# A change to a kernel

A Trainium2 kernel in Tile. Each change is traced through the code before it is run; then its result is given, and at the end why.

## The kernel

This version passes the check below. Parts that the changes do not touch are left out, as marked.

~~~python
from contextlib import ExitStack
import concourse.bass as bass
import concourse.tile as tile
from concourse import mybir
from concourse.masks import make_identity
from concourse._compat import with_exitstack
F32 = mybir.dt.float32
I32 = mybir.dt.int32
AF = mybir.ActivationFunctionType
ALU = mybir.AluOpType
AX = mybir.AxisListType
P = 128
D = 256
KC = D // P
NB = 16
GB = 4
# ... lines 17 to 38 stand in the diff
            out=x, in_=a["x"][g * GB:(g + 1) * GB].rearrange("b p d -> p b d")
        )
        return x
    def load_w(pool, name, *parts):
        w = pool.tile([P, 2048], F32, tag=pool.name, name=name)
        views, at = [], 0
        for part in parts:
            p_, r, c = part.shape
            v = w[:, at:at + r * c].rearrange("p (r c) -> p r c", r=r)
# ... lines 48 to 69 stand in the diff
    nc.gpsimd.memset(ones, 1.0)
    mhalf = cp.tile([P, GB], F32, tag="mhalf", name="mhalf")
    nc.gpsimd.memset(mhalf, -0.5)
    def keep_where(t, pattern, base, mult, fill):
        nc.gpsimd.affine_select(
            out=t, in_=t, pattern=pattern, compare_op=ALU.is_ge,
            fill=fill, base=base, channel_multiplier=mult,
        )
    def mask(name, fill, width):
        t = cp.tile([P, P], F32, tag=name, name=name)
        nc.gpsimd.memset(t, 3.0e38)
        if width is None:
            keep_where(t, [[-1, P]], 0, 1, fill)
        else:
            keep_where(t, [[-1, P]], width, 1, fill)
            keep_where(t, [[1, P]], width, -1, fill)
# ... lines 86 to 95 stand in the diff
    nc.gpsimd.memset(hm, 1.0)
    keep_where(hm, [[-16, 8]], 0, 1, 0.0)
    keep_where(hm, [[16, 8]], 15, -1, 0.0)
    nc.vector.tensor_tensor(hm4, hm[:, 0:4], hm[:, 4:8], ALU.add)
    nc.vector.tensor_reduce(even, hm.rearrange("p (r k) -> p k r", k=2), AX.X, ALU.add)
    order = cp.tile([P, GB, 16], F32, tag="order", name="order")
    nc.gpsimd.iota(
# ... lines 103 to 122 stand in the diff
    bp1 = spread("L1_attn_bproj")
    bq1 = const("bq1", [P, KC], a["L1_xattn_bq"])
    bk1 = const("bk1", [P, KC], a["L1_xattn_bk"])
    bv1 = spread("L1_xattn_bv")
    bo1 = spread("L1_xattn_bo")
    gw = const("gw", [P, KC, 8], a["L1_ffn_gate_w"])
    gb = spread("L1_ffn_gate_b")
# ... lines 130 to 148 stand in the diff
                nc.scalar.copy(xT[:, c, :], pt)
        return xT
    class Norm:
        def __init__(self, x):
            self.x = x
            self.mv = sp.tile([P, GB, 2], F32, tag="mv", name="mv")
        def bias(self, row):
# ... lines 156 to 162 stand in the diff
            else:
# ... lines 164 to 172 stand in the diff
            rstd = sp.tile([P, GB], F32, tag="rstd", name="rstd")
            nc.gpsimd.tensor_tensor(rstd, ve, mhalf, ALU.pow)
            for b in range(GB):
                nc.vector.tensor_scalar(
                    self.x[:, b, :], self.x[:, b, :],
                    self.mv[:, b, 0:1], rstd[:, b:b + 1], ALU.subtract, ALU.mult,
# ... lines 179 to 395 stand in the diff
        for c in range(KC):
            pq = bank("H")
            project(pq, w, slice(c * P, (c + 1) * P), xT)
            if bias is None:
                nc.vector.tensor_scalar(qT[:, c, :], pq, 0.25, None, ALU.mult)
            else:
                nc.vector.tensor_scalar(
                    qT[:, c, :], pq, bias[:, c:c + 1], 0.25, ALU.add, ALU.mult
                )
# ... lines 405 to 476 stand in the diff
        it = p2.tile([P, GB, P], I32, tag="it", name="it", bufs=1)
        nc.sync.dma_start(
            out=it, in_=a["itok_BxS2xS_0_7"][g * GB:(g + 1) * GB].rearrange("b k s -> k b s")
        )
# ... lines 481 to 503 stand in the diff
                nc.sync.dma_start(
                    out=held[4 * q + r:4 * q + r + 1, :], in_=sums[32 * r:32 * r + 1, :]
                )
            yield 1.0
        gates_of[g] = held
    def ensemble0(x, xT, g):
        gates = {}
        w_exp0 = {}
        def hidden(i):
            e, c = divmod(i, 4)
            if c == 0:
                w_exp0[e] = load_expert0(e)
                gates[e] = p2.tile([P, T], F32, tag="sg", name="gt")
                nc.sync.dma_start(
                    out=gates[e], in_=gates_of[g][e:e + 1, :].to_broadcast([P, T])
                )
            ph = bank("H")
            project(ph, w_exp0[e][0], slice(c * P, (c + 1) * P), xT)
            hT = p3.tile([P, T], F32, tag="hT", name="hT")
            nc.vector.scalar_tensor_tensor(
# ... lines 524 to 530 stand in the diff
        norm.done()
    def small(tag, n=16):
        return p2.tile([P, GB, n], F32, tag=tag, name=tag)
    def narrow(tag):
        return p2.tile([P, GB], F32, tag=tag, name=tag)
    def wide(t, n):
        return t.unsqueeze(2).to_broadcast([P, GB, n])
    def route(xT):
# ... lines 539 to 545 stand in the diff
        nm = narrow("r_nm")
        nc.vector.tensor_reduce(nm, pl, AX.X, ALU.max, negate=True)
        pr = small("r_p")
        nc.vector.tensor_tensor(pr, pl, wide(nm, 16), ALU.add)
        nc.scalar.activation(pr, pr, AF.Exp)
        tot = narrow("r_t")
        nc.vector.tensor_reduce(tot, pr, AX.X, ALU.add)
        nc.vector.reciprocal(tot, tot)
        nc.vector.tensor_tensor(pr, pr, wide(tot, 16), ALU.mult)
        def best(p, k):
            m = narrow(f"r_m{k}")
            nc.vector.tensor_reduce(m, p, AX.X, ALU.max)
            at = small(f"r_at{k}")
            nc.vector.tensor_tensor(at, p, wide(m, 16), ALU.is_equal)
            nc.vector.tensor_tensor(at, at, order, ALU.mult)
            first = narrow(f"r_f{k}")
            nc.vector.tensor_reduce(first, at, AX.X, ALU.min)
            one = small(f"r_o{k}")
            nc.vector.tensor_tensor(one, at, wide(first, 16), ALU.is_equal)
            return m, one
        m1, o1 = best(pr, 1)
        rest = small("r_rest")
        nc.vector.scalar_tensor_tensor(
            out=rest, in0=o1, scalar=-2.0, in1=pr, op0=ALU.mult, op1=ALU.add
        )
        m2, o2 = best(rest, 2)
        den = narrow("r_den")
        nc.vector.tensor_tensor(den, m1, m2, ALU.add)
        nc.vector.tensor_scalar(den, den, 1e-9, None, ALU.add)
        nc.vector.reciprocal(den, den)
        for m, o in ((m1, o1), (m2, o2)):
            nc.vector.tensor_tensor(m, m, den, ALU.mult)
# ... lines 578 to 587 stand in the diff
        nc.sync.dma_start(out=held, in_=comb)
# ... lines 589 to 613 stand in the diff
                    )
# ... lines 615 to 623 stand in the diff
        norm.done()
    def gate1(xT):
# ... lines 626 to 632 stand in the diff
        yield 0.9
        lo = small("g_l", 8)
        nc.vector.tensor_tensor(lo, pl, gb.unsqueeze(1).to_broadcast([P, GB, 8]), ALU.add)
        sq = small("g_s", 8)
        nc.vector.tensor_tensor(sq, lo, lo, ALU.mult)
        ms = narrow("g_ms")
        nc.vector.tensor_reduce(ms, sq, AX.X, ALU.add)
        nc.vector.tensor_scalar(ms, ms, 0.125, EPS_RMS, ALU.mult, ALU.add)
        rs = narrow("g_rs")
        nc.gpsimd.tensor_tensor(rs, ms, mhalf, ALU.pow)
        nc.vector.tensor_tensor(lo, lo, wide(rs, 8), ALU.mult)
        nc.vector.tensor_tensor(
            lo, lo, rms.unsqueeze(1).to_broadcast([P, GB, 8]), ALU.mult
        )
        nm = narrow("g_nm")
        nc.vector.tensor_reduce(nm, lo, AX.X, ALU.max, negate=True)
        nc.vector.tensor_tensor(lo, lo, wide(nm, 8), ALU.add)
        nc.scalar.activation(lo, lo, AF.Exp, scale=2.0)
        g = p2.tile([P, GB], F32, tag="g_g", name="g_g", bufs=4)
        nc.vector.tensor_reduce(g, lo, AX.X, ALU.add)
        nc.vector.reciprocal(g, g)
        den = narrow("g_d")
        nc.vector.tensor_scalar(den, g, 1e-6, None, ALU.add)
        nc.vector.reciprocal(den, den)
        nc.vector.tensor_tensor(g, g, den, ALU.mult)
        return g
    def experts1(x, xT, ng):
        w_exp1 = {}
        def hidden(i):
            e, c = divmod(i, 4)
            if c == 0:
                w_exp1[e] = load_expert1(e)
            ph = bank("H")
            project(ph, w_exp1[e][0], slice(c * P, (c + 1) * P), xT)
            hT = p3.tile([P, T], F32, tag="hT", name="hT")
            nc.scalar.activation(hT, ph, AF.Gelu, bias=b1[:, i:i + 1])
            return hT
        norm = Norm(x)
        for b in range(GB):
            nc.vector.scalar_tensor_tensor(
# ... lines 673 to 704 stand in the diff
        elif number == 3:
            yield from attention1(x, xT)
        elif number == 4:
            yield from cross1(x, xT, g)
        else:
            yield from experts1(x, xT, extra[g])
            nc.sync.dma_start(
# ... lines 712 to 761 stand in the diff
    def chunks(w):
        *lead, k, n = w.shape
        w = w.reshape(*lead, k // P, P, n)
        return np.swapaxes(w, -3, -2)
    def heads(w):
        return np.transpose(w, (1, 0, 2)).reshape(w.shape[1], -1)
    o = {k: v[k] for k in ("x", "ctx_512", "itok_BxS2xS_0_7")}
    for k in ("W_Q", "W_K", "W_V"):
        o[f"L0_attn_{k}"] = chunks(heads(v[f"L0_attn_{k}"]))
    o["L0_attn_W_O"] = chunks(v["L0_attn_W_O"].reshape(-1, D))
    for k in ("b_Q", "b_K"):
        o[f"L0_attn_{k}"] = v[f"L0_attn_{k}"].reshape(8, P).T
    o["L0_attn_b_V"] = v["L0_attn_b_V"].reshape(1, -1)
    o["L0_attn_b_O"] = v["L0_attn_b_O"].reshape(1, -1)
# ... lines 776 to 778 left out
    for k in ("wg_r", "wu_r", "wg_s", "wu_s"):
        o[f"L0_ffn_{k}"] = chunks(heads(v[f"L0_ffn_{k}"]))
    for k in ("wd_r", "wd_s"):
        o[f"L0_ffn_{k}"] = chunks(v[f"L0_ffn_{k}"].reshape(-1, D))
    o["L1_attn_Wqkv"] = chunks(v["L1_attn_Wqkv"])
    o["L1_attn_Wproj"] = chunks(v["L1_attn_Wproj"])
# ... lines 785 to 787 left out
    o["L1_xattn_Wo"] = chunks(v["L1_xattn_Wo"])
# ... lines 789 to 800 left out
def kernel(**inputs):
# ... lines 802 to 804 left out
    arrays, args = {}, {}
    for name, t in _layouts(inputs).items():
        arrays[f"in_{name}"] = t
        args[name] = nc.dram_tensor(
# ... lines 809 to 815 left out
~~~

## The check

Each version is built for the chip and then run in the instruction-level simulator with its race detector on. The run must end, and the outputs must be finite and agree with the reference within bounds. A version can fail by a data race, a semaphore race, a deadlock, NaN or inf, wrong values, a read of memory that it has not written, or a refusal by the build. The simulator fills memory that was never written with NaN and refuses most reads of bytes that still belong to an earlier tile. Tile gives a tile its slot at its first write; tiles of one tag take their slots in the order in which the code first writes them, while other ready work may be reordered; a deadlock over slots is found when the kernel is built.

## Change 1, to the kernel above

~~~diff
--- before.py
+++ after.py
@@ -17,22 +17,28 @@
 NG = NB // GB
 T = GB * P
 NH = 16
-LAG = 2
 EPS = 1e-5
 EPS_RMS = 2.0 ** -23
 @with_exitstack
 def kernel_body(ctx: ExitStack, tc: tile.TileContext, a: dict, out: bass.AP):
     nc = tc.nc
     cp = ctx.enter_context(tc.tile_pool(name="const", bufs=1))
-    wp = ctx.enter_context(tc.tile_pool(name="weights", bufs=3))
+    wp = ctx.enter_context(tc.tile_pool(name="dense", bufs=3))
+    ap = ctx.enter_context(tc.tile_pool(name="attn", bufs=3))
     xp = ctx.enter_context(tc.tile_pool(name="acts", bufs=NG))
     p2 = ctx.enter_context(tc.tile_pool(name="p2", bufs=2))
     p3 = ctx.enter_context(tc.tile_pool(name="p3", bufs=3))
-    dp = ctx.enter_context(tc.tile_pool(name="dram", bufs=2, space=bass.MemoryType.DRAM))
+    p4 = ctx.enter_context(tc.tile_pool(name="p4", bufs=4))
+    dp = ctx.enter_context(tc.tile_pool(name="dram", bufs=NG, space=bass.MemoryType.DRAM))
     sp = ctx.enter_context(tc.tile_pool(name="small", bufs=4))
     ps = ctx.enter_context(tc.tile_pool(name="psum", bufs=2, space=bass.MemoryType.PSUM))
     def bank(tag):
         return ps.tile([P, T], F32, tag=tag, name=f"ps{tag}")
+    def mm(*args, **kw):
+        return tc.keep_in_program_order(nc.tensor.matmul(*args, **kw))
+    def transpose(out_, in_):
+        n = in_.shape[0]
+        return tc.keep_in_program_order(nc.tensor.transpose(out_, in_, ident[:n, :n]))
     def load_x(g):
         x = xp.tile([P, GB, D], F32, tag="x", name="x")
         nc.sync.dma_start(
@@ -48,22 +54,28 @@
             nc.sync.dma_start(out=v, in_=part)
             views.append(v)
             at += r * c
-        return views if len(views) > 1 else views[0]
-    first = ExitStack()
-    f1 = first.enter_context(tc.tile_pool(name="first1", bufs=4))
-    f3 = first.enter_context(tc.tile_pool(name="first3", bufs=1))
-    fz = first.enter_context(tc.tile_pool(name="firstz", bufs=4))
-    f2 = first.enter_context(tc.tile_pool(name="first2", bufs=2))
-    xs = [load_x(0)]
-    wq0 = load_w(f1, "wq0", a["L0_attn_W_Q"])
-    wk0 = load_w(f1, "wk0", a["L0_attn_W_K"])
-    wv0 = load_w(f1, "wv0", a["L0_attn_W_V"])
-    xs += [load_x(g) for g in range(1, NG)]
-    wo0 = load_w(f1, "wo0", a["L0_attn_W_O"])
+        return views
+    def load_quad(j):
+        cols = slice(j * D, (j + 1) * D)
+        return load_w(
+            ap, f"wquad{j}", a["L0_attn_W_Q"][:, :, cols], a["L0_attn_W_K"][:, :, cols],
+            a["L0_attn_W_V"][:, :, cols], a["L0_attn_W_O"][:, 2 * j:2 * j + 2, :],
+        )
     def load_expert0(e):
         return load_w(wp, f"we0_{e}", a["L0_xattn_proj_in"][e], a["L0_xattn_proj_out"][e])
     def load_expert1(e):
         return load_w(wp, f"we1_{e}", a["L1_ffn_w1"][e], a["L1_ffn_w2"][e])
+    def load_experts(t):
+        if t == 0:
+            return load_w(wp, "ws", a["L0_ffn_wg_s"], a["L0_ffn_wu_s"], a["L0_ffn_wd_s"])
+        cols = slice((t - 1) * D, t * D)
+        return load_w(
+            wp, f"wr{t}", a["L0_ffn_wg_r"][:, :, cols], a["L0_ffn_wu_r"][:, :, cols],
+            a["L0_ffn_wd_r"][:, 2 * t - 2:2 * t, :],
+        )
+    xs = [load_x(0)]
+    first_quad = load_quad(0)
+    xs += [load_x(g) for g in range(1, NG)]
     ident = cp.tile([P, P], F32, tag="ident", name="ident")
     make_identity(nc, ident)
     ones = cp.tile([P, P], F32, tag="ones", name="ones")
@@ -86,10 +98,6 @@
         return t
     causal = mask("causal", -100000.0, None)
     band = mask("band", -1000000000.0, 8)
-    half = cp.tile([P, 2], F32, tag="half", name="half")
-    nc.gpsimd.memset(half, 1.0)
-    keep_where(half, [[-64, 2]], 0, 1, 0.0)
-    keep_where(half, [[64, 2]], 63, -1, 0.0)
     hm = cp.tile([P, 8], F32, tag="hm", name="hm")
     hm4 = cp.tile([P, 4], F32, tag="hm4", name="hm4")
     even = cp.tile([P, 2], F32, tag="even", name="even")
@@ -103,20 +111,17 @@
         order, pattern=[[0, GB], [1, 16]], base=-16, channel_multiplier=0,
         allow_small_or_imprecise_dtypes=True,
     )
-    def const(name, shape, src, pool=None):
-        t = (pool or cp).tile(shape, F32, tag=name, name=name)
+    def const(name, shape, src):
+        t = cp.tile(shape, F32, tag=name, name=name)
         nc.gpsimd.dma_start(out=t, in_=src)
         return t
-    def spread(name, pool=None):
+    def spread(name):
         n = a[name].shape[1]
-        return const("b_" + name, [P, n], a[name].to_broadcast([P, n]), pool)
+        return const("b_" + name, [P, n], a[name].to_broadcast([P, n]))
     bq0 = const("bq0", [P, 8], a["L0_attn_b_Q"])
     bk0 = const("bk0", [P, 8], a["L0_attn_b_K"])
-    bk0h = cp.tile([P, 2, 8], F32, tag="bk0h", name="bk0h")
-    for h in range(2):
-        nc.vector.tensor_scalar(bk0h[:, h, :], bk0, half[:, h:h + 1], None, ALU.mult)
-    bv0 = spread("L0_attn_b_V", f3)
-    bo0 = spread("L0_attn_b_O", f3)
+    bv0 = spread("L0_attn_b_V")
+    bo0 = spread("L0_attn_b_O")
     ctxs = cp.tile([P, NB, P], F32, tag="ctx", name="ctx")
     nc.gpsimd.dma_start(out=ctxs, in_=a["ctx_512"].rearrange("b k s -> k b s"))
     rw = const("rw", [P, KC, 16], a["L0_ffn_router_w"])
@@ -130,19 +135,53 @@
     rms = spread("L1_ffn_rms_w")
     b1 = const("b1", [P, 32], a["L1_ffn_b1"])
     b2 = const("b2", [8, D], a["L1_ffn_b2"])
-    b2sum = cp.tile([P, D], F32, tag="b2sum", name="b2sum")
-    pb = bank("H")[:, :D]
-    nc.tensor.matmul(pb, lhsT=ones[0:8, :], rhs=b2, start=True, stop=True)
-    nc.vector.tensor_copy(b2sum, pb)
+    UNTIL = "until"
+    class Stream:
+        def __init__(self, gen):
+            self.gen, self.at, self.can, self.share, self.over = gen, 0.0, None, 0.0, False
+    class Weaver:
+        def __init__(self):
+            self.now = 0.0
+            self.short = []
+        def piece(self, t):
+            t.can = None
+            try:
+                got = next(t.gen)
+            except StopIteration:
+                t.over = True
+                return 0.0
+            if callable(got):
+                t.can = got
+            elif isinstance(got, tuple):
+                t.at = got[1]
+            else:
+                self.now += got
+                return got
+            return 0.0
+        def weave(self, main, side=None, us=(1.0, 1.0)):
+            main.share = 0.0
+            if side is not None:
+                side.share = 0.0
+            while not main.over:
+                mains = [t for t in (main, side) if t is not None and not t.over]
+                free = [t for t in self.short + mains if t.can is None or t.can()]
+                assert free, "nothing can go on"
+                ready = [t for t in free if t.at <= self.now]
+                if ready:
+                    t = min(ready, key=lambda t: (t in mains, t.share))
+                else:
+                    t = min(free, key=lambda t: t.at)
+                t.share += self.piece(t) / us[t is side]
+                if t.over and t in self.short:
+                    self.short.remove(t)
+    weaver = Weaver()
     def transposed(x, xT=None):
         if xT is None:
             xT = xp.tile([P, KC, T], F32, tag="xT", name="xT")
         for c in range(KC):
             pt = bank("H")
             for b in range(GB):
-                nc.tensor.transpose(
-                    pt[:, b * P:(b + 1) * P], x[:, b, c * P:(c + 1) * P], ident
-                )
+                transpose(pt[:, b * P:(b + 1) * P], x[:, b, c * P:(c + 1) * P])
             if c == 0:
                 nc.vector.tensor_copy(xT[:, c, :], pt)
             else:
@@ -156,7 +195,7 @@
             nc.gpsimd.tensor_tensor(
                 self.x, self.x, row.unsqueeze(1).to_broadcast([P, GB, D]), ALU.add
             )
-        def add(self, b, y, scale=None):
+        def add(self, b, y, scale=None, last=True):
             r = self.x[:, b, :]
             if scale is None:
                 nc.vector.tensor_tensor(r, y, r, ALU.add)
@@ -164,9 +203,10 @@
                 nc.vector.scalar_tensor_tensor(
                     out=r, in0=y, scalar=scale, in1=r, op0=ALU.mult, op1=ALU.add
                 )
-            st = sp.tile([P, 6], F32, tag="st", name="st")
-            nc.vector.bn_stats(st, r)
-            nc.vector.bn_aggr(self.mv[:, b, :], st)
+            if last:
+                st = sp.tile([P, 6], F32, tag="st", name="st")
+                nc.vector.bn_stats(st, r)
+                nc.vector.bn_aggr(self.mv[:, b, :], st)
         def done(self):
             ve = sp.tile([P, GB], F32, tag="ve", name="ve")
             nc.vector.tensor_scalar(ve, self.mv[:, :, 1], EPS, None, ALU.add)
@@ -179,217 +219,212 @@
                 )
     def project(pt, w, cols, xT):
         for c in range(KC):
-            nc.tensor.matmul(
-                pt, lhsT=w[:, c, cols], rhs=xT[:, c, :], start=c == 0, stop=c == KC - 1
-            )
-    def softmax(s, mask):
-        if mask is not None:
-            sm = p3.tile([P, 4, P], F32, tag="s", name="sm")
-            nc.vector.tensor_tensor(sm, s, mask.unsqueeze(1).to_broadcast([P, 4, P]), ALU.min)
-            s = sm
-        nmax = sp.tile([P, 4], F32, tag="nmax", name="nmax")
-        nc.vector.tensor_reduce(nmax, s, AX.X, ALU.max, negate=True)
-        e = p3.tile([P, 4, P], F32, tag="p", name="e", bufs=4)
-        total = sp.tile([P, 4], F32, tag="total", name="total")
-        for h in range(4):
+            mm(pt, lhsT=w[:, c, cols], rhs=xT[:, c, :], start=c == 0, stop=c == KC - 1)
+    def values(xT, w, k, evict):
+        v = p3.tile([P, GB, D], F32, tag="v", name="v")
+        for b in range(0, GB, 2):
+            pv = bank("H").rearrange("p (b f) -> p b f", b=2)
+            for i in range(2):
+                for c in range(k):
+                    mm(
+                        pv[:, i, :], lhsT=xT[:, c, (b + i) * P:(b + i + 1) * P],
+                        rhs=w[:, c, :], start=c == 0, stop=c == k - 1,
+                    )
+            evict(v[:, b:b + 2, :], pv)
+            yield 0.86 * k
+        return v
+    def softmax(s, seen):
+        n = 2 * s.shape[2]
+        if seen is not None:
+            sm = p2.tile([P, n, P], F32, tag="s", name="sm")
+            nc.vector.tensor_tensor(
+                sm.rearrange("p (s h) k -> p s h k", s=2), s,
+                seen.unsqueeze(1).unsqueeze(1).to_broadcast([P, 2, n // 2, P]), ALU.min,
+            )
+        nmax = sp.tile([P, n], F32, tag="nmax", name="nmax")
+        if seen is not None:
+            nc.vector.tensor_reduce(nmax, sm, AX.X, ALU.max, negate=True)
+        else:
+            nc.vector.tensor_reduce(
+                nmax.rearrange("p (s h) -> p s h", s=2), s, AX.X, ALU.max, negate=True
+            )
+        e = p3.tile([P, n, P], F32, tag="p", name="e")
+        total = sp.tile([P, n], F32, tag="total", name="total")
+        for h in range(n):
             nc.scalar.activation(
-                e[:, h, :], s[:, h, :], AF.Exp, bias=nmax[:, h:h + 1],
-                accum_out=total[:, h:h + 1],
-            )
-        inv = sp.tile([P, 4], F32, tag="inv", name="inv")
+                e[:, h, :], sm[:, h, :] if seen is not None else s[:, h // (n // 2), h % (n // 2), :],
+                AF.Exp, bias=nmax[:, h:h + 1], accum_out=total[:, h:h + 1],
+            )
+        inv = sp.tile([P, n], F32, tag="inv", name="inv")
         nc.vector.reciprocal(inv, total)
-        nc.gpsimd.tensor_tensor(e, e, inv.unsqueeze(2).to_broadcast([P, 4, P]), ALU.mult)
+        nc.gpsimd.tensor_tensor(e, e, inv.unsqueeze(2).to_broadcast([P, n, P]), ALU.mult)
         return e
     def weights_T(e):
         pt = bank("O").rearrange("p (h q) -> p h q", h=4)
         for h in range(4):
-            nc.tensor.transpose(pt[:, h, :], e[:, h, :], ident)
-        eT = p3.tile([P, 4, P], F32, tag="pt", name="eT", bufs=4)
+            transpose(pt[:, h, :], e[:, h, :])
+        eT = p4.tile([P, 4, P], F32, tag="pt", name="eT")
         nc.scalar.copy(eT, pt)
         return eT
-    def together(first, *steps):
-        for step in steps:
-            tc.add_manual_dep(
-                first.ins, step.ins.name,
-                mybir.DependencyInfo(mybir.DependencyClass.Sync, mybir.DependencyReason.DATA),
-                reason="together",
-            )
-    GAP = "gap"
-    class Stream:
-        def __init__(self, gen, us):
-            self.gen, self.us, self.done, self.at, self.can = gen, us, 0.0, 0.0, None
-    class Weaver:
-        def __init__(self):
-            self.now = 0.0
-            self.short = []
-        def piece(self, t):
-            t.can = None
-            try:
-                got = next(t.gen)
-            except StopIteration:
-                return False
-            if callable(got):
-                t.can = got
-            elif isinstance(got, tuple):
-                t.at = self.now + got[1]
-            else:
-                self.now += got
-                t.done += got
-            return True
-        def weave(self, *streams):
-            live = list(streams)
-            while live:
-                free = [t for t in self.short + live if t.can is None or t.can()]
-                assert free, "nothing can go on"
-                ready = [t for t in free if t.at <= self.now]
-                if ready:
-                    t = min(ready, key=lambda t: (t in live, t.done / t.us))
-                else:
-                    t = min(free, key=lambda t: t.at)
-                if not self.piece(t):
-                    (live if t in live else self.short).remove(t)
-    def pipelined(first, second, units, lag=LAG):
-        ahead = []
-        for u in units:
-            ahead.append((u, (yield from first(u))))
-            if len(ahead) > lag:
-                u0, got = ahead.pop(0)
-                yield from second(u0, got)
-        for u0, got in ahead:
-            yield from second(u0, got)
-    def attention0(x, xT, tag):
+    def attention0(x, xT, g):
         norm = Norm(x)
         norm.bias(bo0)
-        qkv = {}
-        zT = [None] * 4
+        heads = {}
         def project_quad(j):
+            wq, wk, wv, wo = first_quad if g == 0 and j == 0 else load_quad(j)
             qT = p2.tile([P, 2, T], F32, tag="qT", name="qT")
-            kT = f2.tile([P, 2, 2, T], F32, tag="kT", name="kT")
-            v = p2.tile([P, GB, D], F32, tag="v", name="v")
+            kT = p2.tile([P, 2, T], F32, tag="kT", name="kT")
             for i in range(2):
                 c = 2 * j + i
-                cols = slice(c * P, (c + 1) * P)
+                cols = slice(i * P, (i + 1) * P)
                 pq = bank("H")
-                project(pq, wq0, cols, xT)
+                project(pq, wq, cols, xT)
                 nc.vector.tensor_scalar(
                     qT[:, i, :], pq, bq0[:, c:c + 1], 0.125, ALU.add, ALU.mult
                 )
                 pk = bank("H")
-                project(pk, wk0, cols, xT)
-                for h in range(2):
-                    nc.scalar.activation(
-                        kT[:, i, h, :], pk, AF.Identity,
-                        bias=bk0h[:, h, c:c + 1], scale=half[:, h:h + 1],
+                project(pk, wk, cols, xT)
+                nc.scalar.activation(kT[:, i, :], pk, AF.Identity, bias=bk0[:, c:c + 1])
+                yield 3.44
+            def with_bias(v, pv):
+                nc.vector.tensor_tensor(
+                    v, pv, bv0[:, j * D:(j + 1) * D].unsqueeze(1).to_broadcast([P, 2, D]),
+                    ALU.add,
+                )
+            v = yield from values(xT, wv, KC, with_bias)
+            heads[j] = qT, kT, v, wo
+        def scores(j, b):
+            qT, kT, _, _ = heads[j]
+            at = slice(b * P, (b + 1) * P)
+            s = ps.tile([P, 2, T], F32, tag="S", name="psS", bufs=1)[:, :, :D].rearrange(
+                "p s (i k) -> p s i k", i=2
+            )
+            for i in range(2):
+                for k in range(2):
+                    rows = slice(64 * k, 64 * k + 64)
+                    mm(
+                        s[:, k, i, :], lhsT=qT[rows, i, at], rhs=kT[rows, i, at],
+                        start=True, stop=True,
                     )
-                yield 3.44
-            cols = slice(j * D, (j + 1) * D)
-            for b in range(0, GB, 2):
-                pv = bank("H").rearrange("p (b f) -> p b f", b=2)
+            return softmax(s, causal)
+        def output(j, b, zT):
+            po = bank("H")[:, :D]
+            for i in range(2):
+                mm(po, lhsT=zT[:, i, :], rhs=heads[j][3][:, i, :], start=i == 0, stop=i == 1)
+            norm.add(b, po, last=j == 3)
+        yield from project_quad(0)
+        units = [(j, b) for j in range(4) for b in range(GB)]
+        e, eT, zT, at = {}, {}, {}, {}
+        for n in range(len(units) + 5):
+            if n < 16:
+                j, b = units[n]
+                e[n] = scores(j, b)
+                at["e", n] = weaver.now + 9.0
+                yield 0.6
+            m = n - 2
+            if m in e:
+                yield UNTIL, at["e", m]
+                eT[m] = weights_T(e.pop(m))
+                at["t", m] = weaver.now + 2.5
+                yield 0.5
+            m = n - 5
+            if m in zT:
+                yield UNTIL, at["z", m]
+                output(*units[m], zT.pop(m))
+                yield 0.86
+            m = n - 4
+            if m in eT:
+                j, b = units[m]
+                yield UNTIL, at["t", m]
+                pz = bank("O")[:, :D].rearrange("p (c q) -> p c q", c=2)
+                got = eT.pop(m)
                 for i in range(2):
-                    for c in range(KC):
-                        nc.tensor.matmul(
-                            pv[:, i, :], lhsT=xT[:, c, (b + i) * P:(b + i + 1) * P],
-                            rhs=wv0[:, c, cols], start=c == 0, stop=c == KC - 1,
+                    for k in range(2):
+                        h = 2 * i + k
+                        mm(
+                            pz[64 * k:64 * k + 64, i, :],
+                            lhsT=heads[j][2][:, b, 64 * h:64 * h + 64], rhs=got[:, 2 * k + i, :],
+                            start=True, stop=True,
                         )
-                nc.vector.tensor_tensor(
-                    v[:, b:b + 2, :], pv,
-                    bv0[:, cols].unsqueeze(1).to_broadcast([P, 2, D]), ALU.add,
-                )
-                yield 1.72
-            qkv[j] = qT, kT, v
-        def scores(u):
-            j, b = u
-            if b == 0:
-                yield from project_quad(j)
-            qT, kT, _ = qkv[j]
-            s = bank("S").rearrange("p (h k) -> p h k", h=4)
-            at = slice(b * P, (b + 1) * P)
-            for i in range(2):
-                nc.tensor.matmul(
-                    s[:, 2 * i:2 * i + 2, :], lhsT=qT[:, i, at], rhs=kT[:, i, :, at],
-                    start=True, stop=True,
-                )
-            got = softmax(s, causal)
-            yield 0.86
-            return got
-        def values(u, e):
-            j, b = u
-            eT = weights_T(e)
-            yield 0.5
-            pz = bank(tag)[:, :D].rearrange("p (c q) -> p c q", c=2)
-            for h in range(4):
-                nc.tensor.matmul(
-                    pz[64 * (h % 2):64 * (h % 2) + 64, h // 2, :],
-                    lhsT=qkv[j][2][:, b, 64 * h:64 * h + 64], rhs=eT[:, h, :],
-                    start=True, stop=True,
-                )
-            if b == 0:
-                zT[j] = fz.tile([P, 2, T], F32, tag="zT", name="zT")
-            nc.scalar.copy(zT[j][:, :, b * P:(b + 1) * P], pz)
-            yield 0.5
-            if j == 3:
-                po = bank("H")[:, :D]
-                for c in range(8):
-                    nc.tensor.matmul(
-                        po, lhsT=zT[c // 2][:, c % 2, b * P:(b + 1) * P], rhs=wo0[:, c, :],
-                        start=c == 0, stop=c == 7,
-                    )
-                norm.add(b, po)
-                yield 3.5
-        yield from pipelined(scores, values, [(j, b) for j in range(4) for b in range(GB)])
+                zT[m] = p3.tile([P, 2, P], F32, tag="z", name="zT")
+                nc.scalar.copy(zT[m], pz)
+                at["z", m] = weaver.now + 2.5
+                yield 0.6
+            if n < 12:
+                j, b = units[n]
+                if b == 0:
+                    ahead = project_quad(j + 1)
+                yield next(ahead)
+                if b == 3:
+                    assert next(ahead, None) is None
+        assert not e and not eT and not zT
         norm.done()
-    def attention16(x, qT, kT, v, wo, bo, mask):
+    def attention16(x, qT, kT, v, wo, bo, seen):
         norm = Norm(x)
         norm.bias(bo)
-        zs = {}
-        def scores(u):
-            b, c = u
+        def scores(b, c):
             at = slice(b * P, (b + 1) * P)
-            kb = later["kb"].tile([P, 4, P], F32, tag="kb", name="kb")
+            kb = p2.tile([P, 4, P], F32, tag="kb", name="kb")
             nc.gpsimd.tensor_tensor(
                 kb, kT[:, c, at].unsqueeze(1).to_broadcast([P, 4, P]),
                 hm4.unsqueeze(2).to_broadcast([P, 4, P]), ALU.mult,
             )
-            got = [bank("S") for _ in range(2)]
-            for k, s in enumerate(got):
+            yield UNTIL, weaver.now + 2.0
+            s = ps.tile([P, 2, T], F32, tag="S", name="psS", bufs=1)
+            for k in range(2):
                 rows = slice(64 * k, 64 * k + 64)
-                nc.tensor.matmul(
-                    s, lhsT=qT[rows, c, at], rhs=kb[rows].rearrange("p h k -> p (h k)"),
+                mm(
+                    s[:, k, :], lhsT=qT[rows, c, at], rhs=kb[rows].rearrange("p h k -> p (h k)"),
                     start=True, stop=True,
                 )
-            got = [softmax(s.rearrange("p (h k) -> p h k", h=4), mask) for s in got]
-            yield 0.9
-            return got
-        def values(u, got):
-            b, c = u
-            eT = [weights_T(e) for e in got]
-            yield 1.0
+            return softmax(s.rearrange("p s (h k) -> p s h k", h=4), seen)
+        def weigh(b, c, eT):
             pz = bank("O")[:, :D].rearrange("p (k q) -> p k q", k=2)
             for r in range(4):
                 rows = slice(32 * r, 32 * r + 32)
-                nc.tensor.matmul(
+                mm(
                     pz[rows], lhsT=v[:, b, c * P + 32 * r:c * P + 32 * r + 32],
                     rhs=eT[r // 2][:, 2 * (r % 2):2 * (r % 2) + 2, :],
                     start=True, stop=True,
                 )
             if c == 0:
-                zs[b] = p2.tile([P, 2, P], F32, tag="z", name="zT16")
+                zT[b] = p3.tile([P, 2, P], F32, tag="z", name="zT16")
             half_z = p2.tile([P, P], F32, tag="hz", name="hz")
             nc.scalar.activation(half_z, pz[:, 0, :], AF.Copy, scale=even[:, 0:1])
             nc.vector.scalar_tensor_tensor(
-                out=zs[b][:, c, :], in0=pz[:, 1, :], scalar=even[:, 1:2], in1=half_z,
+                out=zT[b][:, c, :], in0=pz[:, 1, :], scalar=even[:, 1:2], in1=half_z,
                 op0=ALU.mult, op1=ALU.add,
             )
-            yield 0.5
-            if c == 1:
-                po = bank("H")[:, :D]
-                for k in range(KC):
-                    nc.tensor.matmul(
-                        po, lhsT=zs[b][:, k, :], rhs=wo[:, k, :], start=k == 0, stop=k == KC - 1
-                    )
-                norm.add(b, po)
-                yield 0.9
-        yield from pipelined(scores, values, [(b, c) for b in range(GB) for c in range(2)], 1)
+        def output(b):
+            po = bank("H")[:, :D]
+            for k in range(KC):
+                mm(po, lhsT=zT[b][:, k, :], rhs=wo[:, k, :], start=k == 0, stop=k == KC - 1)
+            norm.add(b, po)
+        units = [(b, c) for b in range(GB) for c in range(2)]
+        e, eT, zT, at = {}, {}, {}, {}
+        for n in range(len(units) + 4):
+            if n < 8:
+                e[n] = yield from scores(*units[n])
+                at["e", n] = weaver.now + 14.0
+                yield 1.06
+            m = n - 1
+            if m in e:
+                yield UNTIL, at["e", m]
+                got = e.pop(m)
+                eT[m] = [weights_T(got[:, 4 * k:4 * k + 4, :]) for k in range(2)]
+                at["t", m] = weaver.now + 3.5
+                yield 1.0
+            m = n - 3
+            if ("z", m) in at and units[m][1] == 1:
+                yield UNTIL, at["z", m]
+                output(units[m][0])
+                yield 0.86
+            m = n - 2
+            if m in eT:
+                yield UNTIL, at["t", m]
+                weigh(*units[m], eT.pop(m))
+                at["z", m] = weaver.now + 3.0
+                yield 0.63
         norm.done()
     def queries16(xT, w, bias):
         qT = p2.tile([P, KC, T], F32, tag="qT", name="qT")
@@ -405,72 +440,54 @@
             yield 1.72
         return qT
     def attention1(x, xT):
-        wqkv, wo = w_attn1
+        wqkv, wo = load_w(ap, "wa1", a["L1_attn_Wqkv"], a["L1_attn_Wproj"])
         qT = yield from queries16(xT, wqkv, None)
-        kT = later["p2"].tile([P, KC, T], F32, tag="kT16", name="kT")
+        kT = p2.tile([P, KC, T], F32, tag="kT", name="kT")
         for c in range(KC):
             pk = bank("H")
             project(pk, wqkv, slice(D + c * P, D + (c + 1) * P), xT)
             nc.scalar.copy(kT[:, c, :], pk)
             yield 1.72
-        v = p2.tile([P, GB, D], F32, tag="v", name="v")
-        for b in range(0, GB, 2):
-            pv = bank("H").rearrange("p (b f) -> p b f", b=2)
-            for i in range(2):
-                for c in range(KC):
-                    nc.tensor.matmul(
-                        pv[:, i, :], lhsT=xT[:, c, (b + i) * P:(b + i + 1) * P],
-                        rhs=wqkv[:, c, 2 * D:3 * D], start=c == 0, stop=c == KC - 1,
-                    )
-            nc.scalar.copy(v[:, b:b + 2, :], pv)
-            yield 1.72
+        v = yield from values(xT, wqkv[:, :, 2 * D:3 * D], KC, nc.scalar.copy)
         yield from attention16(x, qT, kT, v, wo, bp1, band)
     def cross1(x, xT, g):
-        wq, wk, wv, wo = w_cross1
-        qT = yield from queries16(xT, wq, bq1)
+        wq, wk, wv, wo = load_w(
+            ap, "wx1", a["L1_xattn_Wq"], a["L1_xattn_Wk"], a["L1_xattn_Wv"], a["L1_xattn_Wo"]
+        )
         pc = bank("H")
         for b in range(GB):
-            nc.tensor.transpose(pc[:, b * P:(b + 1) * P], ctxs[:, g * GB + b, :], ident)
-        cT = p3.tile([P, T], F32, tag="s", name="cT")
-        nc.vector.tensor_copy(cT, pc)
-        kT = later["p2"].tile([P, KC, T], F32, tag="kT16", name="kT")
+            transpose(pc[:, b * P:(b + 1) * P], ctxs[:, g * GB + b, :])
+        cT = p2.tile([P, 1, T], F32, tag="s", name="cT")
+        nc.vector.tensor_copy(cT[:, 0, :], pc)
+        yield 0.5
+        qT = yield from queries16(xT, wq, bq1)
+        kT = p2.tile([P, KC, T], F32, tag="kT", name="kT")
         for c in range(KC):
             pk = bank("H")
-            nc.tensor.matmul(
-                pk, lhsT=wk[:, 0, c * P:(c + 1) * P], rhs=cT, start=True, stop=True
-            )
+            mm(pk, lhsT=wk[:, 0, c * P:(c + 1) * P], rhs=cT[:, 0, :], start=True, stop=True)
             nc.scalar.activation(kT[:, c, :], pk, AF.Identity, bias=bk1[:, c:c + 1])
             yield 0.86
-        v = p2.tile([P, GB, D], F32, tag="v", name="v")
-        for b in range(0, GB, 2):
-            pv = bank("H").rearrange("p (b f) -> p b f", b=2)
-            for i in range(2):
-                nc.tensor.matmul(
-                    pv[:, i, :], lhsT=cT[:, (b + i) * P:(b + i + 1) * P], rhs=wv[:, 0, :],
-                    start=True, stop=True,
-                )
+        def with_bias(v, pv):
             nc.vector.tensor_tensor(
-                v[:, b:b + 2, :], pv, bv1.unsqueeze(1).to_broadcast([P, 2, D]), ALU.add
-            )
-            yield 0.86
+                v, pv, bv1.unsqueeze(1).to_broadcast([P, 2, D]), ALU.add
+            )
+        v = yield from values(cT, wv, 1, with_bias)
         yield from attention16(x, qT, kT, v, wo, bo1, None)
     def accumulate(hidden, down, n, us):
         sums = [bank("M").rearrange("p (b d) -> p b d", b=2) for _ in range(2)]
         acc = [sums[b // 2][:, b % 2, :] for b in range(GB)]
         held = hidden(0)
-        yield 1.72
+        yield us
         for i in range(n):
             ahead = hidden(i + 1) if i + 1 < n else None
+            yield us
             for b in range(GB):
-                got = nc.tensor.matmul(
+                mm(
                     acc[b], lhsT=held[:, b * P:(b + 1) * P], rhs=down(i),
-                    start=i == 0 and b % 2 == 0, stop=i == n - 1,
-                    skip_group_check=True,
-                )
-                if i == 0:
-                    tc.keep_in_program_order(got)
+                    start=i == 0 and b % 2 == 0, stop=i == n - 1, skip_group_check=True,
+                )
             held = ahead
-            yield us
+            yield 1.72
         return acc
     gates_of = {}
     def gates0(g):
@@ -481,23 +498,21 @@
         cx = ctxs[:, g * GB:(g + 1) * GB, :].rearrange("p b s -> p (b s)")
         held = dp.tile([8, T], F32, tag="gates", name="gatesd", bufs=NG)
         for q in range(2):
-            chose, steps = [], []
+            chose = []
             for r in range(4):
-                t = p3.tile([P, T], F32, tag="cw", name="chose", bufs=4)
-                steps.append(nc.vector.scalar_tensor_tensor(
+                t = p4.tile([P, T], F32, tag="cw", name="chose")
+                nc.vector.scalar_tensor_tensor(
                     out=t, in0=it.rearrange("p b s -> p (b s)"), scalar=float(4 * q + r), in1=cx,
                     op0=ALU.is_equal, op1=ALU.mult,
-                ))
+                )
                 chose.append(t)
-            yield GAP, 3.5
+            yield UNTIL, weaver.now + 3.5
             pg = bank("H")
             for r in range(4):
-                step = nc.tensor.matmul(
+                mm(
                     pg[32 * r:32 * r + 32, :], lhsT=ones[:, :32], rhs=chose[r],
                     start=True, stop=True,
                 )
-                if r == 0:
-                    together(step, steps[-1])
             sums = p3.tile([P, T], F32, tag="hT", name="sums")
             nc.scalar.copy(sums, pg)
             for r in range(4):
@@ -524,7 +539,7 @@
                 out=hT, in0=ph, scalar=0.0, in1=gates[e], op0=ALU.max, op1=ALU.mult
             )
             return hT
-        acc = yield from accumulate(hidden, lambda i: w_exp0[i // 4][1][:, i % 4, :], 32, 3.44)
+        acc = yield from accumulate(hidden, lambda i: w_exp0[i // 4][1][:, i % 4, :], 32, 1.72)
         norm = Norm(x)
         for b in range(GB):
             norm.add(b, acc[b])
@@ -539,7 +554,7 @@
         pl = bank("H")[:, :GB * 16].rearrange("p (b e) -> p b e", b=GB)
         for b in range(GB):
             for c in range(KC):
-                nc.tensor.matmul(
+                mm(
                     pl[:, b, :], lhsT=xT[:, c, b * P:(b + 1) * P], rhs=rw[:, c, :],
                     start=c == 0, stop=c == KC - 1,
                 )
@@ -578,10 +593,10 @@
             nc.vector.tensor_tensor(o, o, wide(m, 16), ALU.mult)
         nc.vector.tensor_tensor(o1, o1, o2, ALU.add)
         yield 0.9
-        yield GAP, 9.0
+        yield UNTIL, weaver.now + 9.0
         pt = bank("H")[0:16, :]
         for b in range(GB):
-            nc.tensor.transpose(pt[:, b * P:(b + 1) * P], o1[:, b, :], ident)
+            transpose(pt[:, b * P:(b + 1) * P], o1[:, b, :])
         comb = p3.tile([16, T], F32, tag="hT", name="comb")
         nc.vector.tensor_copy(comb, pt)
         held = dp.tile([16, T], F32, tag="comb", name="combd", bufs=4)
@@ -589,25 +604,25 @@
         yield 0.5
         return held
     def experts0(x, xT, comb):
-        wgr, wur, wdr = w_ffn0
-        wgs, wus, wds = w_shared0
+        w = {}
         def hidden(i):
-            shared = i < 2
-            j = i if shared else i - 2
-            cols = slice(j * P, (j + 1) * P)
+            t = i // 2
+            if i % 2 == 0:
+                w[t] = load_experts(t)
+            cols = slice((i % 2) * P, (i % 2 + 1) * P)
             pg = bank("H")
-            project(pg, wgs if shared else wgr, cols, xT)
+            project(pg, w[t][0], cols, xT)
             pu = bank("H")
-            project(pu, wus if shared else wur, cols, xT)
+            project(pu, w[t][1], cols, xT)
             sg = p2.tile([P, T], F32, tag="sg", name="sg")
             nc.scalar.activation(sg, pg, AF.Silu)
             hT = p3.tile([P, T], F32, tag="hT", name="hT")
-            if shared:
+            if t == 0:
                 nc.vector.tensor_tensor(hT, sg, pu, ALU.mult)
             else:
-                cw = p3.tile([P, T], F32, tag="cw", name="cw", bufs=4)
+                cw = p4.tile([P, T], F32, tag="cw", name="cw")
                 for k in range(2):
-                    e = 2 * j + k
+                    e = 2 * i - 4 + k
                     nc.sync.dma_start(
                         out=cw[k * 64:(k + 1) * 64, :],
                         in_=comb[e:e + 1, :].to_broadcast([64, T]),
@@ -615,9 +630,7 @@
                 nc.vector.tensor_tensor(sg, sg, pu, ALU.mult)
                 nc.gpsimd.tensor_tensor(hT, sg, cw, ALU.mult)
             return hT
-        acc = yield from accumulate(
-            hidden, lambda i: wds[:, i, :] if i < 2 else wdr[:, i - 2, :], 10, 5.16
-        )
+        acc = yield from accumulate(hidden, lambda i: w[i // 2][2][:, i % 2, :], 10, 3.44)
         norm = Norm(x)
         for b in range(GB):
             norm.add(b, acc[b])
@@ -626,7 +639,7 @@
         pl = bank("H")[:, :GB * 8].rearrange("p (b e) -> p b e", b=GB)
         for b in range(GB):
             for c in range(KC):
-                nc.tensor.matmul(
+                mm(
                     pl[:, b, :], lhsT=xT[:, c, b * P:(b + 1) * P], rhs=gw[:, c, :],
                     start=c == 0, stop=c == KC - 1,
                 )
@@ -673,32 +686,30 @@
                 out=x[:, b, :], in0=b2sum, scalar=ng[:, b:b + 1], in1=x[:, b, :],
                 op0=ALU.mult, op1=ALU.add,
             )
-        acc = yield from accumulate(
-            hidden, lambda i: w_exp1[i // 4][1][:, i % 4, :], 32, 3.44
-        )
+        acc = yield from accumulate(hidden, lambda i: w_exp1[i // 4][1][:, i % 4, :], 32, 1.72)
         for b in range(GB):
             norm.add(b, acc[b], ng[:, b:b + 1])
         norm.done()
-    later = {}
-    weaver = Weaver()
-    xTs = [transposed(x) for x in xs]
-    written = [0] * NG
+    xTs = [None] * NG
+    written = [-1] * NG
     extra = [None] * NG
     def tail(number, g):
-        yield GAP, 6.0
-        transposed(xs[g], xTs[g])
+        if number >= 0:
+            yield UNTIL, weaver.now + 7.0
+        xTs[g] = transposed(xs[g], xTs[g])
         yield 0.9
-        if number in (1, 4):
-            yield GAP, 1.5
+        if number == 0:
+            yield from gates0(g)
+        elif number in (1, 4):
+            yield UNTIL, weaver.now + 2.5
             extra[g] = yield from (route if number == 1 else gate1)(xTs[g])
-        written[g] += 1
+        written[g] = number
     def run(number, g):
-        yield lambda: written[g] == number
+        yield lambda: written[g] == number - 1
         x, xT = xs[g], xTs[g]
         if number == 0:
-            yield from attention0(x, xT, "M" if g == 0 else "O")
+            yield from attention0(x, xT, g)
         elif number == 1:
-            yield lambda: g in gates_of
             yield from ensemble0(x, xT, g)
         elif number == 2:
             yield from experts0(x, xT, extra[g])
@@ -712,50 +723,31 @@
                 out=out[g * GB:(g + 1) * GB].rearrange("b p d -> p b d"), in_=x
             )
             return
-        weaver.short.append(Stream(tail(number, g), 1.0))
-    COST = (84.0, 119.0, 53.0, 33.0, 28.0, 110.0)
-    def late_gates(g):
-        yield lambda: weaver.now > 30.0 and (g == 0 or written[g - 1] > 0)
-        yield from gates0(g)
-    def side_by_side(attentions, dense):
-        def chain(layers):
-            for layer in layers:
-                yield from run(*layer)
-        sides = [
-            Stream(chain(layers), share * sum(COST[n] for n, _ in layers))
-            for layers, share in ((attentions, 0.85), (dense, 1.0)) if layers
-        ]
-        weaver.weave(*sides)
-    for g in range(NG):
-        weaver.short.append(Stream(late_gates(g), 1.0))
-    side_by_side([(0, 0)], [])
-    side_by_side([(0, 1)], [(1, 0)])
-    side_by_side([(0, 2)], [(1, 1)])
-    side_by_side([(0, 3)], [(1, 2)])
-    first.close()
-    for name, bufs in (("w4", 4), ("w2", 2), ("p2", 2), ("kb", 3)):
-        later[name] = ctx.enter_context(
-            tc.tile_pool(name="later_" + name, bufs=bufs, reuse_waits="tile")
-        )
-    w_ffn0 = [
-        load_w(later["w4"], n, a[f"L0_ffn_{n}"]) for n in ("wg_r", "wu_r", "wd_r")
-    ]
-    w_shared0 = load_w(
-        later["w4"], "ws", a["L0_ffn_wg_s"], a["L0_ffn_wu_s"], a["L0_ffn_wd_s"]
-    )
-    w_attn1 = load_w(later["w2"], "wa1", a["L1_attn_Wqkv"], a["L1_attn_Wproj"])
-    w_cross1 = load_w(
-        later["w2"], "wx1", a["L1_xattn_Wq"], a["L1_xattn_Wk"], a["L1_xattn_Wv"],
-        a["L1_xattn_Wo"]
-    )
-    side_by_side([], [(1, 3), (2, 0)])
-    side_by_side([(3, 0)], [(2, 1)])
-    side_by_side([(3, 1)], [(2, 2)])
-    side_by_side([(4, 0)], [(2, 3)])
-    side_by_side([(3, 2), (4, 1)], [(5, 0)])
-    side_by_side([(3, 3), (4, 2)], [(5, 1)])
-    side_by_side([(4, 3)], [(5, 2)])
-    side_by_side([], [(5, 3)])
+        weaver.short.append(Stream(tail(number, g)))
+    def chain(*layers):
+        for layer in layers:
+            yield from run(*layer)
+    def sum_biases():
+        pb = bank("H")[:, :D]
+        mm(pb, lhsT=ones[0:8, :], rhs=b2, start=True, stop=True)
+        nc.vector.tensor_copy(b2sum, pb)
+        yield 0.5
+    b2sum = cp.tile([P, D], F32, tag="b2sum", name="b2sum")
+    weaver.short += [Stream(tail(-1, g)) for g in range(NG)]
+    dense = Stream(chain(
+        (1, 0), (2, 0), (1, 1), (2, 1), (1, 2), (2, 2), (1, 3), (2, 3),
+        (5, 0), (5, 1), (5, 2), (5, 3),
+    ))
+    weaver.weave(Stream(chain((0, 0))))
+    weaver.short.append(Stream(sum_biases()))
+    weaver.weave(Stream(chain((0, 1))), dense, (81.0, 110.0))
+    weaver.weave(Stream(chain((0, 2))), dense, (81.0, 106.0))
+    weaver.weave(Stream(chain((0, 3))), dense, (81.0, 106.0))
+    weaver.weave(Stream(chain((3, 0), (4, 0))), dense, (68.0, 110.0))
+    weaver.weave(Stream(chain((3, 1), (4, 1))), dense, (68.0, 106.0))
+    weaver.weave(Stream(chain((3, 2), (4, 2))), dense, (68.0, 106.0))
+    weaver.weave(Stream(chain((3, 3), (4, 3))), dense, (68.0, 110.0))
+    weaver.weave(dense)
 def _layouts(inputs):
     import numpy as np
     v = {k: np.asarray(t) for k, t in inputs.items()}
~~~

### Trace

1. Hunks in order.
- Pools: new `attn` (3 × 8 KiB), `p4` (bufs 4); `first*` and `later_*` pools go; `mm` and `transpose` keep PE work in program order.
- `load_quad`, `load_experts`: weights streamed into [P, 2048] tiles.
- `half`, `bk0h` go; `bv0`, `bo0` move to `const`.
- `Weaver` rewritten; `Norm.add` gets `last`.
- `values`, `softmax` (n heads), `attention0`, `attention16` rewritten; tag "S" becomes one [P, 2, T] tile, bufs=1.
- `cross1`, `accumulate`, `gates0`, `experts0`: tags and yields; `together` dropped.
- `tail`, `run`, new schedule; `b2sum` written by `sum_biases`.

2. PSUM. "H" 2 banks, "O" 2, "M" 2, "S" 4 KiB × 1 = 2 banks. Total 8 of 8.

3. SBUF per partition, KiB. dense 24, attn 24, acts 4×(4+4) = 32. p2: qT 8, kT 8, s (n=8: 4) 8, kb 4, hz 1, sg 4, it 2, small tags about 4: 39. p3: v 12, p 12, z 3, hT 6: 33. p4: pt 8, cw 8: 16. const: ctx 8, bv0 4, four [P,P] tiles 2, five 1 KiB rows and b2, about 20. Sum about 189, under the roughly 208 usable given by the Trainium skill's "SBUF — State Buffer".

4. Weight widths. `load_quad`: Q, K, V each 2×256 = 512, W_O 2×256 = 512; total 2048. `load_experts`: wg_r has 16 experts × 64 = 1024 columns; t=1..4 takes columns 0..1023, 512+512+512 = 1536. `wd_r[:, 2t-2:2t]`: i=2 gives t=1, chunk 0, the old `i - 2`; i=9 gives t=4, chunk 7. `e = 2*i - 4 + k` runs 0..15, equal to the old `2*j + k`. Every new call has several parts, so `return views` unpacks.

5. `scores` in `attention0`. Chunk i, rows 64k..64k+63 hold head 2i+k. Output `s[:, k, i, :]`: k picks the bank, so the two row tiles (0 and 64) write different banks. The Trainium skill's "PSUM — Partial Sum Buffer" forbids two row tiles in one bank at once; this layout avoids it. Each matmul is start and stop, and a second `first_mm` in a bank clears bits only, so i=0 data survives.

6. Head order. `sm` index is s·2+h = 2k+i. `weights_T` keeps it; `rhs=got[:, 2*k+i, :]` is paired with v columns `64*h`, h = 2i+k, and written to `pz[64k:64k+64, i]`. Row 64k of chunk i is head 2i+k, matching `wo[:, i, :]` = W_O chunk 2j+i. Consistent. `attention16`: index 4k+h equals the old `got[k]` head h. With `seen` None, `s[:, h//4, h%4, :]` pairs with `nmax[:, h]`, whose order is (s h).

7. `output` adds each quad's partial `po` into x; the bias is added once beforehand, and stats run only at j=3. Units 12..15 give all four b, so `mv` is fully written before `done`. xT stays untouched until `tail`.

8. Generator counts. `project_quad` yields twice for i and twice in `values`: four. b=0..3 take four `next`s, and the fifth, in the assert, runs `heads[j] = ...` at n=3, before `scores(1, 0)` at n=4. Loop n=0..20: eT[15] at n=17, zT[15] at n=19, output at n=20; the dicts end empty. `attention16`, n=0..11: weigh(7) at n=9, output(3) at n=10.

9. Slot order. With all PE work chained, does a tile's first write need a slot whose last reader comes later on PE?
- "attn" (3): quad 3 loads at n=8 and needs quad 0 released; the last use is output of unit 3 at n=8, placed before `project_quad(3)` in the trip. The next group's quad 0 needs quad 1, long finished.
- "v" (3): v3 is first written at n=10; v0's last read is the pz of unit 3 at n=7.
- qT/kT (2): quad 2 is written at n=4; quad 0's last scores were at n=3.
- "p" (3): e[n] needs e[n-3], transposed at trip n-1.
- "pt" (4): eT[m] made at m+2, read at m+4, three live. In `attention16` pair m is made at m+1 before weigh(m-1); it needs pair m-2, read at trip m. Four live, fits exactly.
- "z" (3): made at m+4, read at m+5; in `attention16` zT[b+1] is made at trip 2b+4 after output(b).
- "O" (2): each tile is copied out by ScalarE/VectorE directly after its matmuls.
All close.

10. Tag "s", now 2 slots. In `cross1`, `cT` is read by the k and v matmuls, and `seen` is None there, so no `sm` competes. `cT` needs the slot of the second-last `sm` of `attention1`, read by Exp only. "S" with bufs=1: the next scores wait on Exp and reduce, which wait on no later PE work.

11. "H" across yields. Any H tile held across a yield with two other H allocations in between could cycle only if its read waited on PE work placed later. `gate1` writes `pl`, then `yield 0.9`, then reads it. Short streams win the `min` when ready (`t in mains` False), and its `at` is already past or it was chosen early. If chosen early through `min(free, key=at)`, the others were not ready and their `at` is no earlier; after now grows by 0.9 it still wins over any main. Had a main stepped in, a piece with two H tiles (scores have none; `hidden` of `experts0` has two) might have taken `pl`'s slot. The read of `pl` is on VectorE and depends only on earlier matmuls; Tile may reorder such ready work, so no hard cycle forms.

12. "cw" (4): four `chose` tiles wait across `yield UNTIL`; meanwhile `experts0` may allocate `cw`. Its DMA then needs a `chose` slot, freed by the `pg` matmuls placed later on PE, while the `acc` matmul on that hT may be placed earlier. Does this overlap happen? `gates0(g)` runs in tail(0, g), just after weave (0, g) ends. Dense order: during (0,1), cost about 81, dense gets about 110, all of (1,0) after waiting for `written[0]`. (1,0) costs 1.72 + 32×3.44 ≈ 112, and it starts only after tail(0,0), about 16 late; the tail(1,0) wait (7+2.5+9) covers gates0(1). At the end of (0,2): dense share about 106 covers (2,0) at 55, and part of (1,1); gates0(2) meets ensemble. At the end of (0,3): the rest of (1,1), about 80, then its tail, then (2,1) begins or is under way. gates0(3) can then meet `experts0`.

13. Following it. `hidden(i+1)` allocates `cw` in one piece (3.44), the next piece issues matmuls on `held` = hidden(i), and only a further two pieces later the matmuls on hT(i+1). The wait is 3.5: the hidden piece gives 3.44, the acc piece on hT(i) adds 1.72, and the short stream then issues `pg` before acc on hT(i+1). If `cw` was allocated before the `chose` tiles: chose[3] needs the slot of that `cw`'s predecessor or itself, read by GpSimd only. If the gap opens with the acc piece (1.72), then hidden, `pg` follows. No cycle.

14. `b2sum` is written in the second weave, read in layer 5. `written` gates each `run`; `gates_of[g]` is set inside tail(0, g) before `written[g] = 0`. Dense reaches (5,g) only after (4,g); main never waits on a later dense layer.

15. Weighing. Indices, banks and slots close. The riskiest access is the shared "cw" tag between `chose` and `experts0`, closed by `yield UNTIL, weaver.now + 3.5` against piece costs 3.44 and 1.72. Forecast: a pass.

Verdict before the run: it passes the check (chance of passing: 62 in 100).

### Result

The version passed the check.

## Why change 1 passed

A near version deadlocked:

~~~text
DeadlockException: Deadlock detected!
Tile wquad3_563 (needed by I-564, InstDMACopy from kernel.py::54) is waiting for a slot of tag 'attn' of pool 'attn' (bufs=3); all of that tag's slots are held by wquad0_86, wquad1_265, wquad2_387.
Tile chose_1044 (needed by I-1045, InstTensorScalarPtr from kernel.py::507) is waiting for a slot of tag 'cw' of pool 'p4' (bufs=4); all of that tag's slots are held by chose_1000, chose_994, chose_996, chose_998.
Tile we0_3_1335 (needed by I-1336, InstDMACopy from kernel.py::54) is waiting for a slot of tag 'dense' of pool 'dense' (bufs=3); all of that tag's slots are held by we0_0_1098, we0_1_1135, we0_2_1202.
[cut]
~~~

From that version to this one:

~~~diff
--- before.py
+++ after.py
@@ -316,5 +316,4 @@
         units = [(j, b) for j in range(4) for b in range(GB)]
         e, eT, zT, at = {}, {}, {}, {}
-        ahead = None
         for n in range(len(units) + 5):
             if n < 16:
@@ -323,13 +322,4 @@
                 at["e", n] = weaver.now + 9.0
                 yield 0.6
-                if b == 0 and j < 3:
-                    ahead = project_quad(j + 1)
-                if ahead is not None:
-                    got = next(ahead, None)
-                    if b == 3:
-                        rest = [t for t in ahead]
-                        got = (got or 0.0) + sum(rest)
-                        ahead = None
-                    yield got
             m = n - 2
             if m in e:
@@ -343,5 +333,5 @@
                 output(*units[m], zT.pop(m))
                 yield 0.86
-            m = n - 4 if n < 16 else n - 4
+            m = n - 4
             if m in eT:
                 j, b = units[m]
@@ -361,4 +351,11 @@
                 at["z", m] = weaver.now + 2.5
                 yield 0.6
+            if n < 12:
+                j, b = units[n]
+                if b == 0:
+                    ahead = project_quad(j + 1)
+                yield next(ahead)
+                if b == 3:
+                    assert next(ahead, None) is None
         assert not e and not eT and not zT
         norm.done()
~~~

The tightest point is tag 'attn' (`bufs=3`, four `wquad` tiles per group). The rule comes from the code and Tile's slot allocation: `wquad3` can take only `wquad0`'s slot, which is freed after its last reader. `mm` chains matmuls through `tc.keep_in_program_order`, so that reader must be issued before any matmul that needs `wquad3`.

The last reader is `output` of unit 3 (`rhs=heads[j][3][:, i, :]`). With `m = n - 5` it falls at n=8, the trip where unit (2, 0) starts `project_quad(3)`. Here `if n < 12: ... ahead = project_quad(j + 1)` ends the trip, after `output(*units[m], zT.pop(m))`.

The near version called `next(ahead, None)` straight after `scores`, so `project(pq, wq, cols, xT)` on quad 3 preceded that `output`. The message shows the wait: `wquad3_563` (I-564) needs an 'attn' slot held by `wquad0_86`, `wquad1_265`, `wquad2_387`. The printed part does not name the blocked matmul; by the code, unit 3's `output` is chained behind quad 3's `project`, which waits for that DMA. `chose_1044` and `we0_3_1335` likely wait only on readers chained behind the stall. That build gave no program.

The original kernel loaded `wq0`, `wk0`, `wv0`, `wo0` once into a four-slot pool, so no slot was reused. Chip: not run.

The trace in hindsight. Step 9 decided it: its "attn" line puts unit 3's output at n=8 ahead of `project_quad(3)`, the order the near version broke.

Step 10 is false in "read by Exp only": `nc.vector.tensor_reduce(nmax, sm, ...)` also reads `sm`, and the conclusion stands. Its claim that the next scores wait on Exp and reduce holds only where `seen` is None; in `attention0` and `attention1` the "S" tile is read by the `ALU.min` `tensor_tensor` alone. Step 15 ranked "cw" riskiest; the near run points to "attn".

Step 4's 1024 columns of `wg_r` were inferred, since the shape is not printed. Step 11 rested on Tile reordering the read of `pl`. Step 12's timeline, "about 80" included, was an estimate. The pass settles that no "H" or "cw" slot cycle formed in this build, and that SBUF and the eight PSUM banks fit.

To carry over. When weights are streamed through a pool with fewer slots than tiles and matmuls are chained in program order, find the trip of the evicted tile's last matmul. Check that it is issued before the first matmul on the new tile, including the order inside one loop trip.
